# A change to a kernel

A Trainium2 kernel in Tile for eight cores. Each change is traced through the code before it is run; then its result is given, and at the end why.

## The reference

~~~python
import numpy as np
import jax
import jax.numpy as jnp
def _softmax(x, axis=-1):
    return jax.nn.softmax(x, axis=axis)
def _gelu(x):
    return jax.nn.gelu(x, approximate=True)
def _silu(x):
    return jax.nn.silu(x)
def _sigmoid(x):
    return jax.nn.sigmoid(x)
def _layernorm(x, axis=-1, eps=1e-05):
    m = jnp.mean(x, axis=axis, keepdims=True)
    v = jnp.var(x, axis=axis, keepdims=True)
    return (x - m) / jnp.sqrt(v + eps)
def _scatter_add(tgt, idx, src, axis=0):
    return tgt.at[idx].add(src)
def _segment_sum(src, seg, n):
    return jax.ops.segment_sum(src, seg, n)
kernel_name = 'mk_seq_postln_d1_jaxref_r8_803af0'
def setup_float32(seed: int=0):
    np.random.seed(seed)
    _w = jnp.asarray
    def _L0_attn_setup():
        import jax, jax.numpy as jnp
        import numpy as np
        NUM_HEADS = 16
        HIDDEN = 128
        HEAD_DIM = HIDDEN // NUM_HEADS
        def _rope_cos_sin(S, head_dim):
            inv = 1.0 / 10000.0 ** (jnp.arange(0, head_dim, 2, dtype=jnp.float32) / head_dim)
            t = jnp.arange(S, dtype=jnp.float32)
            ang = jnp.outer(t, inv)
            return (jnp.cos(ang), jnp.sin(ang))
        def _apply_rope(x, cos, sin):
            B, S, nh, hd = x.shape
            xr = x[..., 0::2]
            xi = x[..., 1::2]
            c = cos[None, :, None, :]
            s = sin[None, :, None, :]
            or_ = xr * c - xi * s
            oi_ = xr * s + xi * c
            return jnp.stack([or_, oi_], axis=-1).reshape(B, S, nh, hd)
        key = jax.random.key(0)
        k1, k2, k3, k4, k5 = jax.random.split(key, 5)
        std = 1.0 / np.sqrt(HIDDEN)
        return {'x': jax.random.normal(k1, (2, 256, HIDDEN), dtype=jnp.float32), 'wq': jax.random.normal(k2, (HIDDEN, HIDDEN), dtype=jnp.float32) * std, 'wk': jax.random.normal(k3, (HIDDEN, HIDDEN), dtype=jnp.float32) * std, 'wv': jax.random.normal(k4, (HIDDEN, HIDDEN), dtype=jnp.float32) * std, 'wo': jax.random.normal(k5, (HIDDEN, HIDDEN), dtype=jnp.float32) * std}
    _L0_attn_in = _L0_attn_setup()
    def _L0_ffn_setup():
        import jax, jax.numpy as jnp
        import numpy as np
        key = jax.random.key(0)
        kx, kw = jax.random.split(key)
        x = jax.random.normal(kx, (32, 512, 128), dtype=jnp.float32)
        weight = jax.random.normal(kw, (128, 128), dtype=jnp.float32) * 0.01
        return {'x': x, 'weight': weight}
    _L0_ffn_in = _L0_ffn_setup()
    _d = {'L0_attn_x': _L0_attn_in['x'], 'L0_attn_wq': _L0_attn_in['wq'], 'L0_attn_wk': _L0_attn_in['wk'], 'L0_attn_wv': _L0_attn_in['wv'], 'L0_attn_wo': _L0_attn_in['wo'], 'L0_ffn_weight': _L0_ffn_in['weight']}
    _x0 = _d['L0_attn_x']
    _d['L0_attn_x'] = jax.random.normal(jax.random.fold_in(jax.random.key(0), 1), (16, 512, 128), dtype=_x0.dtype)
    del _x0
    return _d
def reference_float32(L0_attn_x, L0_attn_wq, L0_attn_wk, L0_attn_wv, L0_attn_wo, L0_ffn_weight):
    def _L0_attn_ref(x, wq, wk, wv, wo):
        import jax, jax.numpy as jnp
        import numpy as np
        NUM_HEADS = 16
        HIDDEN = 128
        HEAD_DIM = HIDDEN // NUM_HEADS
        def _rope_cos_sin(S, head_dim):
            inv = 1.0 / 10000.0 ** (jnp.arange(0, head_dim, 2, dtype=jnp.float32) / head_dim)
            t = jnp.arange(S, dtype=jnp.float32)
            ang = jnp.outer(t, inv)
            return (jnp.cos(ang), jnp.sin(ang))
        def _apply_rope(x, cos, sin):
            B, S, nh, hd = x.shape
            xr = x[..., 0::2]
            xi = x[..., 1::2]
            c = cos[None, :, None, :]
            s = sin[None, :, None, :]
            or_ = xr * c - xi * s
            oi_ = xr * s + xi * c
            return jnp.stack([or_, oi_], axis=-1).reshape(B, S, nh, hd)
        B, S, H = x.shape
        nh, hd = (NUM_HEADS, HEAD_DIM)
        xq = jnp.einsum('bsh,oh->bso', x, wq).reshape(B, S, nh, hd)
        xk = jnp.einsum('bsh,oh->bso', x, wk).reshape(B, S, nh, hd)
        xv = jnp.einsum('bsh,oh->bso', x, wv).reshape(B, S, nh, hd)
        cos, sin = _rope_cos_sin(S, hd)
        xq = _apply_rope(xq.astype(jnp.float32), cos, sin).astype(x.dtype)
        xk = _apply_rope(xk.astype(jnp.float32), cos, sin).astype(x.dtype)
        scores = jnp.einsum('bqhd,bkhd->bhqk', xq, xk) / np.sqrt(hd)
        probs = jax.nn.softmax(scores.astype(jnp.float32), axis=-1).astype(xq.dtype)
        out = jnp.einsum('bhqk,bkhd->bqhd', probs, xv).reshape(B, S, nh * hd)
        return jnp.einsum('bso,ho->bsh', out, wo)
    def _L0_ffn_ref(x, weight):
        import jax, jax.numpy as jnp
        import numpy as np
        b_weight = jnp.sign(weight)
        return jnp.einsum('bsi,oi->bso', x, b_weight)
    x = L0_attn_x
    x = _layernorm(x + _L0_attn_ref(x, L0_attn_wq, L0_attn_wk, L0_attn_wv, L0_attn_wo), axis=-1)
    x = _layernorm(x + _L0_ffn_ref(x, L0_ffn_weight), axis=-1)
    return x
_drawn_inputs = setup_float32
def setup_float32(seed=0):
    import zlib
    import numpy as np
    out = dict(_drawn_inputs(seed))
    spreads = {}
    factors = {}
    for name, (base, spread) in spreads.items():
        noise = np.random.default_rng([zlib.crc32(name.encode()), seed]).standard_normal(out[name].shape)
        drawn = base * np.exp(spread * noise) if base else spread * noise
        out[name] = jnp.asarray(drawn.astype(out[name].dtype))
    for name, factor in factors.items():
        out[name] = (out[name] * factor).astype(out[name].dtype)
    return out
def setup_inputs():
    return {k: jnp.asarray(v).astype(jnp.bfloat16) for k, v in setup_float32(0).items()}
def reference(**inputs):
    out = reference_float32(**{k: v.astype(jnp.float32) for k, v in inputs.items()})
    return jax.tree.map(lambda v: v.astype(jnp.bfloat16), out)
~~~

## The kernel

This version passes the check below. Lines that stand in the diff are not repeated here, as marked.

~~~python
import ml_dtypes
import numpy as np
import concourse.bass as bass
# ... lines 4 to 261 stand in the diff
~~~

## The check

Each version is built for the chip and then run in the instruction-level simulator with its race detector on. The run must end, and the outputs must be finite and agree with the reference within bounds. A version can fail by a data race, a semaphore race, a deadlock, NaN or inf, wrong values, a read of memory that it has not written, or a refusal by the build. The simulator fills memory that was never written with NaN and refuses most reads of bytes that still belong to an earlier tile. Tile gives a tile its slot at its first write; tiles of one tag take their slots in the order in which the code first writes them, while other ready work may be reordered; a deadlock over slots is found when the kernel is built.

## Change 1, to the kernel above

~~~diff
--- before.py
+++ after.py
@@ -4,258 +4,394 @@
 from concourse import mybir
 F32 = mybir.dt.float32
 BF16 = mybir.dt.bfloat16
+I32 = mybir.dt.int32
 ALU = mybir.AluOpType
 ACTF = mybir.ActivationFunctionType
+AX = mybir.AxisListType
+ENG = mybir.EngineType
 S = 512
 H = 128
 NH = 16
 HD = 8
 EPS = 1e-5
-QB = 256
-NBLK = 4
-BANKS = 32
 GRP = 3
+BLOCKS = [(0, 0, 256), (0, 256, 256), (1, 0, 256), (1, 256, 128), (1, 384, 128)]
+GUARD_G = 8
+LIMIT = 70.0
 def input_shard_spec():
     return {"L0_attn_x": (("core_a", "core_b", "hbm"), None, None)}
 def _consts():
-    ident = np.eye(128, dtype=np.float32)
-    swap = np.zeros((128, 128), np.float32)
-    for j in range(128):
-        swap[j ^ 1, j] = 1.0
-    cen = ident - 1.0 / 128.0
-    sel = np.zeros((128, 4, 128), np.float32)
-    for j in range(4):
-        for a in range(4):
-            sel[32 * j + a, a, :] = 1.0
     o = np.arange(128)
     inv = 1.0 / 10000.0 ** (np.arange(0, HD, 2, dtype=np.float32) / HD)
     ang = np.outer(inv[(o % HD) // 2], np.arange(S, dtype=np.float32))
     cos = np.cos(ang)
     sin = np.sin(ang) * np.where(o % 2 == 0, -1.0, 1.0)[:, None]
     kmask = np.zeros((128, 4), np.float32)
+    hsum = np.zeros((128, NH), np.float32)
     for r in range(128):
         kmask[r, (r % 32) // 8] = 1.0
-    a = np.concatenate([ident, swap, kmask, cen], axis=1)
-    b = np.concatenate([cos, sin], axis=1)
-    c = sel.reshape(128, 512)
-    bf = lambda v: np.ascontiguousarray(v.astype(ml_dtypes.bfloat16))
-    return bf(a), bf(b), bf(c)
+        hsum[r, r // 8] = 1.0
+    bf = lambda v: np.ascontiguousarray(np.concatenate(v, axis=1).astype(ml_dtypes.bfloat16))
+    return bf([cos[:, :256], sin[:, :256], kmask, hsum]), bf([cos[:, 256:], sin[:, 256:]])
 def kernel(tc, ins, outs):
     nc = tc.nc
     x, wq, wk, wv, wo, wf = (ins[k] for k in ("L0_attn_x", "L0_attn_wq", "L0_attn_wk", "L0_attn_wv", "L0_attn_wo", "L0_ffn_weight"))
     out = outs[0]
-    ca, cb, ccst = _consts()
-    ca_d = nc.inline_tensor(ca, "cst_a")
-    cb_d = nc.inline_tensor(cb, "cst_b")
-    cc_d = nc.inline_tensor(ccst, "cst_c")
+    c0, c1 = _consts()
+    c0_d = nc.inline_tensor(c0, "cst_0")
+    c1_d = nc.inline_tensor(c1, "cst_1")
+    scale = float(1.0 / np.sqrt(HD))
     with (
         tc.sbuf_pool(name="cst", bufs=1) as cst,
         tc.sbuf_pool(name="work", bufs=2) as work,
-        tc.sbuf_pool(name="pp", bufs=6) as pp,
+        tc.sbuf_pool(name="pp", bufs=GUARD_G + 6) as pp,
         tc.psum_pool(name="ps", bufs=2) as ps,
         tc.psum_pool(name="pacc", bufs=1) as pacc,
         tc.psum_pool(name="pm", bufs=1) as pm,
+        tc.manual_schedule(engines={ENG.PE, ENG.Activation, ENG.DVE, ENG.SP}),
     ):
-        ca_t = cst.tile([128, ca.shape[1]], BF16, name="ca_t")
-        cb_t = cst.tile([128, 2, S], BF16, name="cb_t")
-        sel_t = cst.tile([128, 4, 128], BF16, name="sel_t")
+        c0_t = cst.tile([128, c0.shape[1]], BF16, name="c0_t")
+        c1_t = cst.tile([128, c1.shape[1]], BF16, name="c1_t")
         w_t = {n: cst.tile([128, 128], BF16, name=f"w_{n}") for n in ("q", "k", "v", "o", "f")}
         x_t = cst.tile([128, 2, 4, H], BF16, name="x_t")
-        nc.sync.dma_start(out=w_t["q"][:], in_=wq[:, :])
-        nc.scalar.dma_start(out=ca_t[:], in_=ca_d[:, :])
         nc.sync.dma_start(out=x_t[:, 0], in_=x[0].rearrange("(p t) h -> p t h", t=4))
         nc.scalar.dma_start(out=w_t["k"][:], in_=wk[:, :])
-        nc.sync.dma_start(out=cb_t[:], in_=cb_d[:, :].rearrange("p (c s) -> p c s", c=2))
-        nc.scalar.dma_start(out=w_t["v"][:], in_=wv[:, :])
-        nc.sync.dma_start(out=sel_t[:], in_=cc_d[:, :].rearrange("p (c s) -> p c s", c=4))
+        nc.sync.dma_start(out=w_t["q"][:], in_=wq[:, :])
+        nc.scalar.dma_start(out=c0_t[:], in_=c0_d[:, :])
+        nc.sync.dma_start(out=w_t["v"][:], in_=wv[:, :])
+        nc.sync.dma_start(out=c1_t[:], in_=c1_d[:, :])
         nc.sync.dma_start(out=x_t[:, 1], in_=x[1].rearrange("(p t) h -> p t h", t=4))
         nc.sync.dma_start(out=w_t["o"][:], in_=wo[:, :])
         nc.sync.dma_start(out=w_t["f"][:], in_=wf[:, :])
-        ident = ca_t[:, 0:128]
-        swap = ca_t[:, 128:256]
-        kmask = ca_t[:, 256:260]
-        cen = ca_t[:, 260:388]
-        negm = cst.tile([128, 2, S], BF16, name="negm")
+        tabs = [[c0_t[:, 0:256], c0_t[:, 256:512]], [c1_t[:, 0:256], c1_t[:, 256:512]]]
+        kmask = c0_t[:, 512:516]
+        hsum = c0_t[:, 516:532]
+        ident_t = cst.tile([128, 128], BF16, name="ident_t")
+        swap_t = cst.tile([128, 128], BF16, name="swap_t")
+        ones_t = cst.tile([128, 128], BF16, name="ones_t")
+        warm = cst.tile([128, 1], BF16, name="warm")
+        nhalf = cst.tile([128, 2], F32, name="nhalf")
         vpad = cst.tile([128, 2, 4, NH, 32], BF16, name="vpad")
-        nc.gpsimd.memset(negm[:], 0.0)
-        nc.gpsimd.memset(vpad[:, 0], 0.0)
-        nc.gpsimd.memset(vpad[:, 1], 0.0)
+        onT_slow = cst.tile([128, 2, S], BF16, name="onT_slow")
+        ident, swap = ident_t[:], swap_t[:]
+        nc.gpsimd.memset(ones_t[:], 1.0)
+        nc.gpsimd.affine_select(out=ident_t[:], in_=ones_t[:], compare_op=ALU.is_equal, fill=0.0, base=0, pattern=[[-1, 128]], channel_multiplier=1)
+        nc.vector.memset(warm[:], 0.0)
+        nc.scalar.activation(warm[:], warm[:], ACTF.Exp)
+        iv = ident_t[:].rearrange("p (i two) -> p i two", two=2)
+        sv = swap_t[:].rearrange("p (i two) -> p i two", two=2)
+        nc.vector.tensor_copy(out=sv[:, :, 0], in_=iv[:, :, 1])
+        nc.vector.tensor_copy(out=sv[:, :, 1], in_=iv[:, :, 0])
+        nc.gpsimd.memset(nhalf[:], -0.5)
         vp = vpad[:].rearrange("p b k (g i) c -> p (b k) g i c", i=2)
-        nc.gpsimd.memset(vp[:, :, :, 0, 16:17], 1.0)
-        nc.gpsimd.memset(vp[:, :, :, 1, 24:25], 1.0)
+        for b in range(2):
+            nc.gpsimd.memset(vpad[:, b], 0.0)
+            nc.gpsimd.memset(vp[:, 4 * b:4 * b + 4, :, 0, 16:17], 1.0)
+            nc.gpsimd.memset(vp[:, 4 * b:4 * b + 4, :, 1, 24:25], 1.0)
+        nc.gpsimd.memset(onT_slow[:], 0.0)
         wT = cst.tile([128, 5, 128], BF16, name="wT")
         xT = cst.tile([128, 2, S], BF16, name="xT")
         st = ps.tile([128, GRP, 1024], BF16, name="st", tag="S")
-        for n, (w, m) in enumerate((("q", ident), ("q", swap), ("k", ident), ("k", swap))):
-            nc.tensor.transpose(st[:, 0, n * 128:(n + 1) * 128], w_t[w][:], m)
         for t in range(4):
             nc.tensor.transpose(st[:, 1, t * 128:(t + 1) * 128], x_t[:, 0, t], ident)
-        nc.tensor.transpose(st[:, 2, 0:128], w_t["v"][:], ident)
-        nc.scalar.copy(out=wT[:, 0:4], in_=st[:, 0, 0:512].rearrange("p (n c) -> p n c", n=4))
-        nc.vector.tensor_copy(out=xT[:, 0].rearrange("h (p t) -> h t p", t=4), in_=st[:, 1, 0:512].rearrange("h (t p) -> h t p", t=4))
-        nc.scalar.copy(out=wT[:, 4], in_=st[:, 2, 0:128])
+        for n, (w, m) in enumerate((("k", ident), ("k", swap), ("q", ident), ("q", swap))):
+            nc.tensor.transpose(st[:, (0, 0, 2, 2)[n], (n % 2) * 128:(n % 2 + 1) * 128], w_t[w][:], m)
+        def xT_half(b, hf, src):
+            nc.vector.tensor_copy(out=xT[:, b].rearrange("h (p t) -> h t p", t=4)[:, :, 64 * hf:64 * hf + 64], in_=src.rearrange("h (t p) -> h t p", t=4)[:, :, 64 * hf:64 * hf + 64])
+        xT_half(0, 0, st[:, 1, 0:512])
+        nc.scalar.copy(out=wT[:, 0:2], in_=st[:, 0, 0:256].rearrange("p (n c) -> p n c", n=2))
+        nc.scalar.copy(out=wT[:, 2:4], in_=st[:, 2, 0:256].rearrange("p (n c) -> p n c", n=2))
+        xT_half(0, 1, st[:, 1, 0:512])
         q_t = cst.tile([128, 2, S], BF16, name="q_t")
         k_t = cst.tile([128, 2, S], BF16, name="k_t")
         kz = cst.tile([128, 4, 2, S], BF16, name="kz")
-        cos, sin = cb_t[:, 0], cb_t[:, 1]
-        def rope(dst, pa, pb):
-            t1 = work.tile([128, S], BF16, name="t1")
-            t2 = work.tile([128, S], BF16, name="t2")
-            nc.vector.tensor_mul(t1[:], pa, cos)
-            nc.vector.tensor_mul(t2[:], pb, sin)
-            nc.vector.tensor_add(dst, t1[:], t2[:])
-        def vproj(b, pv):
-            for kt in range(4):
-                nc.tensor.matmul(pv[:, kt * 128:(kt + 1) * 128], lhsT=xT[:, b, kt * 128:(kt + 1) * 128], rhs=wT[:, 4], start=True, stop=True)
-            for kt in range(4):
-                for i in range(2):
-                    src = pv[:, kt * 128:(kt + 1) * 128].rearrange("p (g i d) -> p g i d", i=2, d=8)[:, :, i]
-                    dst = vpad[:, b, kt].rearrange("p (g i) c -> p g i c", i=2)[:, :, i, 8 * i:8 * i + 8]
-                    nc.vector.tensor_copy(out=dst, in_=src)
+        sq = cst.tile([128, 2, 2, S], BF16, name="sq")
+        def mask(b, hf, a):
+            sl = slice(hf * 256, hf * 256 + 256)
+            nc.vector.tensor_scalar(kz[:, a, b, sl], k_t[:, b, sl], kmask[:, a:a + 1], None, ALU.mult)
+        h0 = slice(0, 256)
         pj = ps.tile([128, GRP, S], F32, name="pj", tag="S")
         pk = pm.tile([128, S], F32, name="pk", tag="M")
-        nc.tensor.matmul(pj[:, 0], lhsT=wT[:, 2], rhs=xT[:, 0], start=True, stop=True)
-        nc.tensor.matmul(pj[:, 1], lhsT=wT[:, 3], rhs=xT[:, 0], start=True, stop=True)
-        nc.tensor.matmul(pj[:, 2], lhsT=wT[:, 0], rhs=xT[:, 0], start=True, stop=True)
-        nc.tensor.matmul(pk[:], lhsT=wT[:, 1], rhs=xT[:, 0], start=True, stop=True)
-        rope(k_t[:, 0], pj[:, 0], pj[:, 1])
-        nc.vector.tensor_scalar(kz[:, 0, 0], k_t[:, 0], kmask[:, 0:1], None, ALU.mult)
-        rope(q_t[:, 0], pj[:, 2], pk[:])
-        for a in range(1, 4):
-            nc.vector.tensor_scalar(kz[:, a, 0], k_t[:, 0], kmask[:, a:a + 1], None, ALU.mult)
-        pv = pm.tile([128, S], F32, name="pv", tag="M")
-        vproj(0, pv)
-        def late_setup():
-            xs = pm.tile([128, 1024], BF16, name="xs", tag="M")
-            for t in range(4):
-                nc.tensor.transpose(xs[:, t * 128:(t + 1) * 128], x_t[:, 1, t], ident)
-            nc.vector.tensor_copy(out=xT[:, 1].rearrange("h (p t) -> h t p", t=4), in_=xs[:, 0:512].rearrange("h (t p) -> h t p", t=4))
-            for dst, n in ((k_t, 2), (q_t, 0)):
-                t1 = work.tile([128, S], BF16, name="t1")
-                t2 = work.tile([128, S], BF16, name="t2")
-                for m, t, tab in ((n, t1, cos), (n + 1, t2, sin)):
-                    pa = pm.tile([128, S], F32, name="pa", tag="M")
-                    nc.tensor.matmul(pa[:], lhsT=wT[:, m], rhs=xT[:, 1], start=True, stop=True)
-                    nc.vector.tensor_mul(t[:], pa[:], tab)
-                nc.vector.tensor_add(dst[:, 1], t1[:], t2[:])
-            for a in range(4):
-                nc.vector.tensor_scalar(kz[:, a, 1], k_t[:, 1], kmask[:, a:a + 1], None, ALU.mult)
-            pv = pm.tile([128, S], F32, name="pv1", tag="M")
-            vproj(1, pv)
+        ev = work.tile([128, 2, 256], BF16, name="ev")
+        ta = work.tile([128, 2, 256], BF16, name="ta")
+        tb = work.tile([128, 2, 256], BF16, name="tb")
+        nc.tensor.matmul(pj[:, 0, 0:256], lhsT=wT[:, 0], rhs=xT[:, 0, h0], start=True, stop=True)
+        nc.tensor.matmul(pj[:, 1, 0:256], lhsT=wT[:, 1], rhs=xT[:, 0, h0], start=True, stop=True)
+        nc.tensor.matmul(pj[:, 2, 0:256], lhsT=wT[:, 2], rhs=xT[:, 0, h0], start=True, stop=True)
+        nc.tensor.matmul(pk[:, 0:256], lhsT=wT[:, 3], rhs=xT[:, 0, h0], start=True, stop=True)
+        nc.scalar.copy(out=ev[:, 0], in_=pj[:, 1, 0:256])
+        nc.scalar.copy(out=ev[:, 1], in_=pk[:, 0:256])
+        nc.vector.tensor_mul(ta[:, 0], pj[:, 0, 0:256], tabs[0][0])
+        nc.vector.tensor_mul(tb[:, 0], ev[:, 0], tabs[0][1])
+        nc.vector.tensor_mul(ta[:, 1], pj[:, 2, 0:256], tabs[0][0])
+        nc.vector.tensor_add(k_t[:, 0, h0], ta[:, 0], tb[:, 0])
+        nc.vector.tensor_mul(tb[:, 1], ev[:, 1], tabs[0][1])
+        mask(0, 0, 0)
+        nc.vector.tensor_add(q_t[:, 0, h0], ta[:, 1], tb[:, 1])
+        mask(0, 0, 1)
+        def rope_half(dst, n, b, hf):
+            sl = slice(hf * 256, hf * 256 + 256)
+            pa = pm.tile([128, 2, 256], F32, name="pa", tag="M")
+            for m in range(2):
+                nc.tensor.matmul(pa[:, m], lhsT=wT[:, n + m], rhs=xT[:, b, sl], start=True, stop=True, skip_group_check=True)
+            t1 = work.tile([128, 2, 256], BF16, name="t1")
+            for m in range(2):
+                nc.vector.tensor_mul(t1[:, m], pa[:, m], tabs[hf][m])
+            nc.vector.tensor_add(dst[:, b, sl], t1[:, 0], t1[:, 1])
+        def squares(b):
+            nc.gpsimd.tensor_tensor(out=sq[:, 0, b], in0=q_t[:, b], in1=q_t[:, b], op=ALU.mult)
+            nc.gpsimd.tensor_tensor(out=sq[:, 1, b], in0=k_t[:, b], in1=k_t[:, b], op=ALU.mult)
+        def wv_t():
+            t = pm.tile([128, 1024], BF16, name="wvp", tag="M")
+            nc.tensor.transpose(t[:, 0:128], w_t["v"][:], ident)
+            nc.vector.tensor_copy(out=wT[:, 4], in_=t[:, 0:128])
+        def x1_t():
+            t = pm.tile([128, 1024], BF16, name="xp", tag="M")
+            for i in range(4):
+                nc.tensor.transpose(t[:, i * 128:(i + 1) * 128], x_t[:, 1, i], ident)
+            xT_half(1, 0, t[:, 0:512])
+            xT_half(1, 1, t[:, 0:512])
+        def vproj(b):
+            pv = pm.tile([128, S], F32, name="pv", tag="M")
+            for kt in range(4):
+                nc.tensor.matmul(pv[:, kt * 128:(kt + 1) * 128], lhsT=xT[:, b, kt * 128:(kt + 1) * 128], rhs=wT[:, 4], start=True, stop=True, skip_group_check=True)
+            for i in range(2):
+                src = pv[:].rearrange("p (g i d) -> p g i d", i=2, d=8)[:, :, i]
+                dst = vpad[:, b].rearrange("p k (g i) c -> p (k g) i c", i=2)[:, :, i, 8 * i:8 * i + 8]
+                nc.vector.tensor_copy(out=dst, in_=src)
         r1 = cst.tile([128, 2, 128], BF16, name="r1")
         r2 = cst.tile([128, 2, 128], BF16, name="r2")
-        def ffn_setup():
+        mT = cst.tile([128, 128], BF16, name="mT")
+        def ffn_a():
             s1 = work.tile([128, 128], BF16, name="s1")
             s2 = work.tile([128, 128], BF16, name="s2")
-            mT = work.tile([128, 128], BF16, name="mT")
             nc.gpsimd.tensor_single_scalar(s1[:], w_t["f"][:], 0.0, ALU.is_gt)
             nc.gpsimd.tensor_single_scalar(s2[:], w_t["f"][:], 0.0, ALU.is_lt)
             nc.gpsimd.tensor_tensor(out=s1[:], in0=s1[:], in1=s2[:], op=ALU.subtract)
             nc.gpsimd.tensor_tensor(out=mT[:], in0=s1[:], in1=ident, op=ALU.add)
+        mm = cst.tile([128, 128], BF16, name="mm")
+        def ffn_b():
             pt = pm.tile([128, 1024], BF16, name="pt", tag="M")
             nc.tensor.transpose(pt[:, 0:128], mT[:], ident)
-            mm = work.tile([128, 128], BF16, name="mm")
             nc.vector.tensor_copy(out=mm[:], in_=pt[:, 0:128])
+            nc.vector.tensor_scalar(r1[:, 1], ident, -1.0 / 128.0, None, ALU.add)
+        def ffn_c():
             pg = pm.tile([128, S], F32, name="pg", tag="M")
-            nc.tensor.matmul(pg[:, 0:128], lhsT=cen, rhs=mm[:], start=True, stop=True)
+            nc.tensor.matmul(pg[:, 0:128], lhsT=r1[:, 1], rhs=mm[:], start=True, stop=True)
             nc.vector.tensor_copy(out=r1[:, 0], in_=pg[:, 0:128])
-            nc.vector.tensor_copy(out=r1[:, 1], in_=ident)
+        def ffn_d():
             ph = pm.tile([128, S], F32, name="ph", tag="M")
             nc.tensor.matmul(ph[:, 0:256], lhsT=w_t["o"][:], rhs=r1[:].rearrange("p a c -> p (a c)"), start=True, stop=True)
             nc.vector.tensor_copy(out=r2[:].rearrange("p a c -> p (a c)"), in_=ph[:, 0:256])
-        seq = [(blk, a, kp, j) for blk in range(NBLK) for a in range(4) for kp in range(2) for j in range(4)]
+        gst = {}
+        def guard_a():
+            pn = pm.tile([128, 2, 8, NH], F32, name="pn", tag="M")
+            for n in range(2):
+                for t in range(8):
+                    nc.tensor.matmul(pn[:, n, t], lhsT=sq[:, n, t // 4, (t % 4) * 128:(t % 4 + 1) * 128], rhs=hsum, start=True, stop=True, skip_group_check=True)
+            nm = work.tile([128, 2, NH], BF16, name="nm")
+            nc.vector.tensor_reduce(out=nm[:], in_=pn[:].rearrange("p n t h -> p n h t"), axis=AX.X, op=ALU.max)
+            gst["nm"] = nm
+        def guard_b():
+            pt = pm.tile([128, 2, 128], BF16, name="gt", tag="M")
+            for n in range(2):
+                nc.tensor.transpose(pt[0:NH, n], gst["nm"][:, n], ident)
+            m2 = work.tile([128, 2], F32, name="m2")
+            nc.vector.tensor_reduce(out=m2[0:NH], in_=pt[0:NH], axis=AX.X, op=ALU.max)
+            m1 = work.tile([128, 1], F32, name="m1")
+            big = work.tile([128, 1], BF16, name="big")
+            nc.vector.tensor_tensor(out=m1[0:NH], in0=m2[0:NH, 0:1], in1=m2[0:NH, 1:2], op=ALU.mult)
+            nc.vector.tensor_scalar(m1[0:NH], m1[0:NH], (LIMIT / scale) ** 2, None, ALU.is_le)
+            nc.vector.tensor_scalar(big[0:NH], m1[0:NH], -1.0, 1.0, ALU.mult, ALU.add)
+            gst["big"] = big
+        flag = cst.tile([1, 1], I32, name="flag")
+        def guard_c():
+            pf = pm.tile([128, S], F32, name="pf", tag="M")
+            nc.tensor.matmul(pf[0:1, 0:1], lhsT=gst["big"][0:NH], rhs=ones_t[0:NH, 0:1], start=True, stop=True)
+            nc.vector.tensor_copy(out=flag[:], in_=pf[0:1, 0:1])
+        def slow_softmax():
+            qs = cst.tile([128, 128], BF16, name="sl_q")
+            ks = cst.tile([128, 4, S], BF16, name="sl_k")
+            vs = cst.tile([128, 4, NH, 32], BF16, name="sl_v")
+            pq = cst.tile([128, S], BF16, name="sl_p")
+            pqT = cst.tile([128, 4, 128], BF16, name="sl_pT")
+            mx = cst.tile([128, 1], F32, name="sl_m")
+            sm = cst.tile([128, NH], F32, name="sl_s")
+            on = cst.tile([128, 128], BF16, name="sl_on")
+            with tc.For_i(0, 8, 1) as it:
+                qf = q_t[:].rearrange("p b s -> p (b s)")
+                nc.vector.tensor_copy(out=qs[:], in_=qf[:, bass.ds(it * 128, 128)])
+                bi = it // 4
+                nc.vector.tensor_copy(out=ks[:], in_=kz[:].rearrange("p a b s -> p b a s")[:, bass.ds(bi, 1)].rearrange("p b a s -> p (b a) s"))
+                nc.vector.tensor_copy(out=vs[:].rearrange("p k h c -> p (k h c)"), in_=vpad[:].rearrange("p b k h c -> p b (k h c)")[:, bass.ds(bi, 1)].rearrange("p b f -> p (b f)"))
+                av = pacc.tile([128, 128], F32, name="sl_av", tag="A")
+                for h in range(NH):
+                    j, a = h // 4, h % 4
+                    rows = slice(32 * j, 32 * j + 32)
+                    sp = ps.tile([128, GRP, 512], F32, name="sl_sp", tag="S")
+                    nc.tensor.matmul(sp[:, 0], lhsT=qs[rows, :], rhs=ks[rows, a], start=True, stop=True)
+                    nc.vector.tensor_reduce(out=mx[:], in_=sp[:, 0], axis=AX.X, op=ALU.max)
+                    nc.vector.tensor_scalar(mx[:], mx[:], -scale, None, ALU.mult)
+                    nc.scalar.activation(pq[:], sp[:, 0], ACTF.Exp, bias=mx[:], scale=scale, accum_out=sm[:, h:h + 1])
+                    pt = pm.tile([128, 4, 128], BF16, name="sl_pt", tag="M")
+                    for kt in range(4):
+                        nc.tensor.transpose(pt[:, kt], pq[:, kt * 128:(kt + 1) * 128], ident)
+                    nc.vector.tensor_copy(out=pqT[:], in_=pt[:])
+                    c = 8 * (a % 2)
+                    for kt in range(4):
+                        nc.tensor.matmul(av[:, 8 * h:8 * h + 8], lhsT=pqT[:, kt], rhs=vs[:, kt, h, c:c + 8], start=kt == 0, stop=kt == 3, skip_group_check=True)
+                nc.vector.reciprocal(sm[:], sm[:])
+                nc.vector.tensor_mul(on[:].rearrange("p (h d) -> p h d", d=8), av[:].rearrange("p (h d) -> p h d", d=8), sm[:].unsqueeze(2).to_broadcast([128, NH, 8]))
+                pt = pm.tile([128, 1024], BF16, name="sl_ot", tag="M")
+                nc.tensor.transpose(pt[:, 0:128], on[:], ident)
+                nc.vector.tensor_copy(out=onT_slow[:].rearrange("p b s -> p (b s)")[:, bass.ds(it * 128, 128)], in_=pt[:, 0:128])
+            nc.vector.memset(q_t[:], 0.0)
+            for p in ptiles.values():
+                nc.vector.memset(p[:], 1.0)
+            for b in range(2):
+                for i in range(2):
+                    nc.vector.memset(vpad[:, b].rearrange("p k (g i) c -> p (k g) i c", i=2)[:, :, i, 8 * i:8 * i + 8], 0.0)
+        def guard():
+            fv = nc.values_load(flag[0:1, 0:1], min_val=0, max_val=NH)
+            with tc.If(fv > 0):
+                slow_softmax()
+        seq = []
+        quads = []
+        for blk, (b, q0, qn) in enumerate(BLOCKS):
+            nk = 512 // qn
+            order = [(a, kp) for kp in range(4 // nk) for a in range(4)] if blk == 0 else [(a, kp) for a in range(4) for kp in range(4 // nk)]
+            for a, kp in order:
+                quads.append((blk, a, kp, len(seq)))
+                seq += [(blk, a, kp, j) for j in range(4)]
         groups = [seq[i:i + GRP] for i in range(0, len(seq), GRP)]
         ptiles = {}
         acc = {}
-        scale = float(1.0 / np.sqrt(HD))
         def scores(g):
             sp = ps.tile([128, GRP, 512], F32, name="sp", tag="S")
             p = pp.tile([128, GRP, 512], BF16, name="p", tag="P")
             grp = groups[g]
-            for c, (blk, a, kp, j) in enumerate(grp):
-                b, q0 = blk // 2, (blk % 2) * QB
-                rows = slice(32 * j, 32 * j + 32)
-                nc.tensor.matmul(sp[:, c].rearrange("p (k q) -> p k q", k=2), lhsT=sel_t[rows, a], rhs=negm[rows, b, q0:q0 + QB].unsqueeze(1).to_broadcast([32, 2, QB]), start=True, stop=False, skip_group_check=True)
-            for h in range(2):
+            for h in range(4):
                 for c, (blk, a, kp, j) in enumerate(grp):
-                    b, q0 = blk // 2, (blk % 2) * QB
+                    b, q0, qn = BLOCKS[blk]
+                    nk = 512 // qn
+                    if h >= nk:
+                        continue
                     rows = slice(32 * j, 32 * j + 32)
-                    kt = 2 * kp + h
-                    nc.tensor.matmul(sp[:, c, h * QB:(h + 1) * QB], lhsT=kz[rows, a, b, kt * 128:(kt + 1) * 128], rhs=q_t[rows, b, q0:q0 + QB], start=False, stop=True, skip_group_check=True)
+                    kt = nk * kp + h
+                    nc.tensor.matmul(sp[:, c, h * qn:(h + 1) * qn], lhsT=kz[rows, a, b, kt * 128:(kt + 1) * 128], rhs=q_t[rows, b, q0:q0 + qn], start=True, stop=True, skip_group_check=True)
             n = len(grp)
             nc.scalar.activation(p[:, 0:n], sp[:, 0:n], ACTF.Exp, scale=scale)
             ptiles[g] = p
-        def av(g):
-            p = ptiles.pop(g)
-            done = None
-            for h in range(2):
-                for c, (blk, a, kp, j) in enumerate(groups[g]):
-                    if blk not in acc:
-                        acc[blk] = pacc.tile([128, 2, QB], F32, name="acc", tag="A")
-                    b = blk // 2
-                    kt = 2 * kp + h
-                    nc.tensor.matmul(acc[blk][32 * j:32 * j + 32, a // 2], lhsT=vpad[:, b, kt, 4 * j + a], rhs=p[:, c, h * QB:(h + 1) * QB], start=(a % 2 == 0 and kt == 0), stop=(a % 2 == 1 and kt == 3), skip_group_check=True, tile_position=(0, 32 * j))
-                    if (a, kt, j) == (3, 3, 3):
-                        done = blk
-            if done is not None:
-                post(done)
-        def post(blk):
-            b, q0 = blk // 2, (blk % 2) * QB
-            av_s = work.tile([128, 2, QB], BF16, name="av_s")
-            for p in range(2):
-                nc.vector.tensor_copy(out=av_s[:, p], in_=acc[blk][:, p])
-            tok = pm.tile([128, 2, 2, 128], BF16, name="tok", tag="M")
-            for t in range(2):
+        later = []
+        def av(quad, g):
+            blk, a, kp, first = quad
+            b, q0, qn = BLOCKS[blk]
+            nk = 512 // qn
+            if blk not in acc:
+                acc[blk] = pacc.tile([128, 2, qn], F32, name="acc", tag="A")
+            for h in range(nk):
+                kt = nk * kp + h
+                for j in range(4):
+                    p = ptiles[(first + j) // GRP]
+                    nc.tensor.matmul(acc[blk][32 * j:32 * j + 32, a // 2], lhsT=vpad[:, b, kt, 4 * j + a], rhs=p[:, (first + j) % GRP, h * qn:(h + 1) * qn], start=(a % 2 == 0 and kt == 0), stop=(a % 2 == 1 and kt == 3), skip_group_check=True, tile_position=(0, 32 * j))
+            if quad is quads[-1] or quads[quads.index(quad) + 1][0] != blk:
+                post(blk, g)
+        def post(blk, g):
+            b, q0, qn = BLOCKS[blk]
+            T = qn // 128
+            last = blk == len(BLOCKS) - 1
+            av_s = work.tile([128, 2, qn], BF16, name="av_s")
+            tk = {}
+            def s_a():
                 for p in range(2):
-                    nc.tensor.transpose(tok[:, t, p], av_s[:, p, t::2], ident)
-            tv = tok[:].rearrange("q t p (j c) -> q (t p j) c", j=4)
-            rec = work.tile([128, 16, 2], F32, name="rec")
-            nc.vector.reciprocal(rec[:], tv[:, :, 16:32:8])
-            on = work.tile([128, 2, 4, 2, 2, 8], BF16, name="on")
-            for t in range(2):
-                for p in range(2):
-                    nc.vector.tensor_mul(on[:, t, :, p], tok[:, t, p].rearrange("q (j c) -> q j c", j=4)[:, :, 0:16].rearrange("q j (i d) -> q j i d", i=2), rec[:].rearrange("q (t p j) i -> q t p j i", t=2, p=2)[:, t, p].unsqueeze(3).to_broadcast([128, 4, 2, 8]))
-            onT_p = pm.tile([128, 2, 128], BF16, name="onT_p", tag="M")
-            for t in range(2):
-                nc.tensor.transpose(onT_p[:, t], on[:, t].rearrange("q j p i d -> q (j p i d)"), ident)
-            onT = work.tile([128, 2, 128], BF16, name="onT")
-            nc.vector.tensor_copy(out=onT[:], in_=onT_p[:])
-            u = pm.tile([128, 2, 2, 128], F32, name="u", tag="M")
-            for t in range(2):
-                o2 = u[:, t].rearrange("p a c -> p (a c)")
-                nc.tensor.matmul(o2, lhsT=xT[:, b, q0 + t:q0 + QB:2], rhs=r1[:].rearrange("p a c -> p (a c)"), start=True, stop=False, skip_group_check=True)
-                nc.tensor.matmul(o2, lhsT=onT[:, t], rhs=r2[:].rearrange("p a c -> p (a c)"), start=False, stop=True, skip_group_check=True)
-            st6 = work.tile([128, 4, 6], F32, name="st6")
-            mv = work.tile([128, 4, 2], F32, name="mv")
-            for n in range(4):
-                nc.vector.bn_stats(st6[:, n], u[:, n // 2, n % 2])
-            for n in range(4):
-                nc.vector.bn_aggr(mv[:, n], st6[:, n])
-            m4 = mv[:].rearrange("p (t a) s -> p t a s", a=2)
-            vv = work.tile([128, 2], F32, name="vv")
-            rs = work.tile([128, 2], F32, name="rs")
-            nc.vector.tensor_scalar(vv[:], m4[:, :, 1, 1], EPS, EPS, ALU.add, ALU.mult)
-            nc.vector.tensor_tensor(out=vv[:], in0=vv[:], in1=m4[:, :, 0, 1], op=ALU.add)
-            nc.scalar.activation(rs[:], vv[:], ACTF.Ln)
-            nc.scalar.activation(rs[:], rs[:], ACTF.Exp, scale=-0.5)
-            res = cst.tile([128, 2, 128], BF16, name=f"res{blk}")
-            for t in range(2):
-                nc.vector.tensor_scalar(res[:, t], u[:, t, 0], mv[:, 2 * t, 0:1], rs[:, t:t + 1], ALU.subtract, ALU.mult)
-            every = cst.tile([128, 8, 256], BF16, name=f"every{blk}")
-            with tc.collective(replica_groups=[list(range(8))], shared_outs=[every[:]], sems=1) as cc:
-                (recv,) = cc.sems
-                inc = cc.remote_dma_broadcast_einops(every[:], res[:].rearrange("p t c -> p (t c)"), remote_sem=recv, repeat="R p f -> S p R f")
-                cc.wait_inc(recv, inc, acquire=[every[:]])
-            ov = out.rearrange("(r b) (k p t) h -> b k p r (t h)", b=2, k=2, p=128)
-            nc.sync.dma_start(out=ov[b, q0 // QB], in_=every[:])
-        lag = 2
-        for g in range(len(groups)):
+                    nc.vector.tensor_copy(out=av_s[:, p], in_=acc[blk][:, p])
+            def s_b():
+                tok = pm.tile([128, T, 2, 128], BF16, name="tok", tag="M")
+                for t in range(T):
+                    for p in range(2):
+                        nc.tensor.transpose(tok[:, t, p], av_s[:, p, t::T], ident)
+                tv = tok[:].rearrange("q t p (j c) -> q (t p j) c", j=4)
+                rec = work.tile([128, 8 * T, 2], F32, name="rec")
+                nc.vector.reciprocal(rec[:], tv[:, :, 16:32:8])
+                on = work.tile([128, T, 4, 2, 2, 8], BF16, name="on")
+                for t in range(T):
+                    for p in range(2):
+                        nc.vector.tensor_mul(on[:, t, :, p], tok[:, t, p].rearrange("q (j c) -> q j c", j=4)[:, :, 0:16].rearrange("q j (i d) -> q j i d", i=2), rec[:].rearrange("q (t p j) i -> q t p j i", t=T, p=2)[:, t, p].unsqueeze(3).to_broadcast([128, 4, 2, 8]))
+                tk["on"] = on
+            def s_d():
+                onT_p = pm.tile([128, T, 128], BF16, name="onT_p", tag="M")
+                for t in range(T):
+                    nc.tensor.transpose(onT_p[:, t], tk["on"][:, t].rearrange("q j p i d -> q (j p i d)"), ident)
+                onT = work.tile([128, T, 128], BF16, name="onT")
+                nc.vector.tensor_tensor(out=onT[:], in0=onT_p[:], in1=onT_slow[:, b, q0:q0 + qn].rearrange("o (p t) -> o t p", t=T), op=ALU.add)
+                tk["onT"] = onT
+            def s_e():
+                u = pm.tile([128, T, 2, 128], F32, name="u", tag="M")
+                for t in range(T):
+                    o2 = u[:, t].rearrange("p a c -> p (a c)")
+                    nc.tensor.matmul(o2, lhsT=xT[:, b, q0 + t:q0 + qn:T], rhs=r1[:].rearrange("p a c -> p (a c)"), start=True, stop=False, skip_group_check=True)
+                    nc.tensor.matmul(o2, lhsT=tk["onT"][:, t], rhs=r2[:].rearrange("p a c -> p (a c)"), start=False, stop=True, skip_group_check=True)
+                st6 = work.tile([128, 2 * T, 6], F32, name="st6")
+                mv = work.tile([128, 2 * T, 2], F32, name="mv")
+                for n in range(2 * T):
+                    nc.vector.bn_stats(st6[:, n], u[:, n // 2, n % 2])
+                for n in range(2 * T):
+                    nc.vector.bn_aggr(mv[:, n], st6[:, n])
+                m4 = mv[:].rearrange("p (t a) s -> p t a s", a=2)
+                vv = work.tile([128, T], F32, name="vv")
+                rs = work.tile([128, T], F32, name="rs")
+                nc.vector.tensor_scalar(vv[:], m4[:, :, 1, 1], EPS, EPS, ALU.add, ALU.mult)
+                nc.vector.tensor_tensor(out=vv[:], in0=vv[:], in1=m4[:, :, 0, 1], op=ALU.add)
+                nc.gpsimd.tensor_tensor(out=rs[:], in0=vv[:], in1=nhalf[:, 0:T], op=ALU.pow)
+                tk["f"] = (u, mv, rs)
+            def s_f():
+                u, mv, rs = tk["f"]
+                res = cst.tile([128, T, 128], BF16, name=f"res{blk}")
+                for t in range(T):
+                    nc.vector.tensor_scalar(res[:, t], u[:, t, 0], mv[:, 2 * t, 0:1], rs[:, t:t + 1], ALU.subtract, ALU.mult)
+                every = cst.tile([128, 8, T * 128], BF16, name=f"every{blk}")
+                with tc.collective(replica_groups=[list(range(8))], shared_outs=[every[:]], sems=1) as cc:
+                    (recv,) = cc.sems
+                    inc = cc.remote_dma_broadcast_einops(every[:], res[:].rearrange("p t c -> p (t c)"), remote_sem=recv, repeat="R p f -> S p R f")
+                    cc.wait_inc(recv, inc, acquire=[every[:]])
+                ov = out.rearrange("(r b) s h -> b s r h", b=2)[b, q0:q0 + qn].rearrange("(p t) r h -> p r t h", t=T)
+                nc.sync.dma_start(out=ov, in_=every[:].rearrange("p r (t h) -> p r t h", t=T))
+            s_a()
+            for d, f in ((1, s_b), (2, s_d), (3, s_e), (4, s_f)):
+                later.append((g + d, f))
+        fills = {
+            0: [lambda: rope_half(k_t, 0, 0, 1), lambda: mask(0, 0, 2), lambda: mask(0, 0, 3)],
+            1: [lambda: [mask(0, 1, a) for a in range(4)], lambda: rope_half(q_t, 2, 0, 1), wv_t],
+            2: [x1_t, lambda: squares(0)],
+            3: [lambda: rope_half(k_t, 0, 1, 0), lambda: rope_half(k_t, 0, 1, 1)],
+            4: [lambda: rope_half(q_t, 2, 1, 0), lambda: rope_half(q_t, 2, 1, 1), lambda: squares(1)],
+            5: [lambda: vproj(0), lambda: [mask(1, h, a) for h in range(2) for a in range(4)]],
+            6: [lambda: vproj(1), ffn_a],
+            7: [guard_a],
+            8: [guard_b],
+            9: [guard_c],
+            13: [ffn_b],
+            14: [ffn_c],
+            15: [ffn_d],
+        }
+        quads.sort(key=lambda t: t[:3])
+        todo = list(quads)
+        G = len(groups)
+        for g in range(G):
             scores(g)
-            if g == 1:
-                late_setup()
-            if g == 4:
-                ffn_setup()
-            if g >= lag:
-                av(g - lag)
-        for g in range(len(groups) - lag, len(groups)):
-            av(g)
+            for f in fills.get(g, ()):
+                f()
+            if g == GUARD_G + 2:
+                guard()
+            for it in [i for i in later if i[0] <= g]:
+                later.remove(it)
+                it[1]()
+            if g >= GUARD_G + 2:
+                if todo and (todo[0][3] + 3) // GRP <= g - 2:
+                    av(todo.pop(0), g)
+        while todo:
+            av(todo.pop(0), G)
+            while later:
+                later.pop(0)[1]()
+        while later:
+            later.pop(0)[1]()
~~~

### Trace

1. The hunk, in order.
   - Constants: identity, swap, centring and selector leave DRAM. `c0` holds cos, sin, `kmask`, `hsum` for the first half; `c1` holds cos, sin for the second. `BLOCKS` becomes five.
   - Pools: `pp` goes to 14 slots; `tc.manual_schedule` is opened for PE, Activation, DVE, SP.
   - Setup: on-chip `ident_t`, `swap_t`, `ones_t`, `nhalf`, `onT_slow`; weight order in `wT` swapped; half-width rope.
   - Scores: the `negm` matmul is removed; each score matmul has `start=True`.
   - New guard: `sq`, `pn`, `gt`, `pf`, `flag`, `tc.If`, `slow_softmax`.
   - AV runs by quads, `post` is split into deferred stages, `rs` becomes a GpSimd pow, and there are five collectives.

2. Constants. Column counts: 256+256+4+16 = 532, so `c0_t[:, 512:516]` is `kmask` and `516:532` is `hsum`. `c1` has 512 columns. For identity, `affine_select` computes p − i and keeps the one where it equals zero. `sv[:, :, 0]` takes odd identity columns: swap[2i+1, 2i] = 1, matching the removed `swap[j ^ 1, j]`. `ones_t` is written before it is read, in the line above. Closed by those lines.

3. Does the new `wT` order match its readers? Transposes run k, k-swap, q, q-swap into `st[:, 0]` and `st[:, 2]`, copied to `wT[:, 0:2]` and `wT[:, 2:4]`. Startup: `pj[:,0]` and `pj[:,1]` are k and k-swap; `pj[:,2]` and `pk` are q and q-swap. `ta[:,0]+tb[:,0]` gives k and `ta[:,1]+tb[:,1]` gives q. Later calls use `rope_half(k_t, 0, ...)` and `rope_half(q_t, 2, ...)`. They agree. `wT[:, 4]` is written in fill 1; `vproj` first runs in fill 5.

4. Are half-width reads ever ahead of their writes? Block 0 visits kp 0 for a = 0..3, then kp 1.
   - Group 0 is units 0–2, a = 0, key tiles 0 and 1, query half 0: written at startup.
   - Group 1 touches a = 1, masked at startup. Group 2 reaches a = 2 (unit 8), masked in fill 0.
   - Unit 12 (a = 3) is in group 4. Unit 16 (kp 1) is in group 5; half 1 is roped in fill 0 and masked in fill 1.
   - Block 1 starts at unit 32, group 10; its q half is fill 1.
   - Block 2 starts at unit 64, group 21; batch 1 is complete after fill 5.
   `squares(0)` is fill 2 and `squares(1)` is fill 4, each after its q and k. `guard_a` at 7 follows both. Closed.

5. PSUM space: `ps` takes 2 × 3 banks, `pacc` one, `pm` one: 8 of 8. `pn` is 2·8·16·4 = 1024 bytes; `pa` and `u` at T = 2 are 2048 bytes. Every M tile fits a bank.

6. Do the repeated starts lose sums? The Trainium skill's PSUM page states that `first_mm` clears written-bits over the bank and the written quadrants, but not data. Score matmuls are single complete products, at disjoint columns, so cleared bits do not matter. The same holds for `pa`, `pn`, `pv`. Within one `sp` tile, score bank `c` is written from only one row group j, so different row tiles do not share a bank there.
   For `acc`, the start is at `a % 2 == 0 and kt == 0`. The a = 2 start clears bits of the a = 0, 1 half too; that half must be finished. `quads.sort(key=lambda t: t[:3])` gives a order, so a = 1, kt = 3 precedes a = 2. Each j has its own quadrant. Closed.

7. Can the P slots deadlock? 128 units make 43 groups; the last holds two. AV starts at g = 10, one quad per trip. Sorted block 0 firsts are 0, 16, 4, 20, 8, 24, 12, 28, consumed at g = 10..17.
   - p(14) takes the slot of p(0): units 0–2, consumed at 10.
   - p(15) takes the slot of p(1): units 3–5, last at 12.
   - p(16) takes the slot of p(6): units 18–20, last at 13.
   - p(18) takes the slot of p(2): units 6–8, last at 14. p(19) takes the slot of p(3): units 9–11, last at 14.
   Afterwards quad i is read near g = 10 + i; for example p(30) takes the slot of p(16), whose last unit 50 is quad 12, read at g = 22. The readiness test first delays quad 24: (96+3)//3 = 33, so g = 35. Quads 30 and 31 fall in the drain, when no new P tile is written. No cycle.

8. Is the single M slot trapped while `u` is live? `u` is written in `s_e` and last read in `s_f`, one trip later. Block posts are at 17, 25, 33, 39 and the drain. Their `s_e`/`s_f` trips are 20/21, 28/29, 36/37, 42/drain. Fills end at 15 and no other stage of a different block lies between. In the drain, quad 30 precedes the leftover `s_f`; it writes `acc`, not M, and block 3's `s_a` has already read the old `acc`. Closed.

9. Guard arithmetic. `pn` rows are tokens, columns heads. `nm` is the maximum over eight token tiles; transposes give [16, 128] each for q and k; `m2` is [16, 2]. The product bound is tested against (70/scale)². `big` is zero when safe. The [16,1] by [16,1] matmul counts unsafe heads into `flag`. With q and k elements of about unit variance and 8 dimensions, squared norms around 30 give a logit bound near 10, far below 70. The slow branch is therefore not taken, and unshifted exponentials stay finite. The old code also shifted by zero.

10. Would the slow branch corrupt live tiles or stop the build? `guard()` runs after `scores(10)` and before the first `av`, so `ptiles` holds exactly 11 live tiles. Its S, A and M tiles are used within it; no `acc` exists yet and no `u` is live. The operands are of legal widths: `sl_sp` writes 512 columns to one bank and `sl_av` 512 bytes. How the builder treats the branch under `manual_schedule` is not shown; this remains residual risk.

11. Post algebra. `r1[:, 1]` is ident − 1/128: 127/128 and −1/128 are exact in bf16. It is symmetric, so it serves as the former `cen` in `ffn_c`, and centring leaves the variance unchanged. `r1` and `r2` end at trip 15; `s_e` starts at 20. Tokens `t::T` put token q0 + T·q + t on partition q, and `"(p t) r h -> p r t h"` stores it there, for T = 2 and T = 1.

12. GpSimd operands: `vv`, `nhalf`, `sq`, `s1`, `mT` are all SBUF, as the GpSimd engine page of the Trainium skill requires by denying PSUM. `vv` is positive, so pow −0.5 equals the former Ln and Exp pair. The Trainium skill does not say whether pow is accepted there. `onT` takes one PSUM and one SBUF input, within the one-PSUM-input limit. `onT_slow` is zeroed before that read.

13. Collectives: each block has its own `res`, `every` and `recv`, and waits with `acquire` before the output DMA. The new blocks follow the same protocol with separate buffers, so no increment is shared by name.

14. Weighing. No certain fault was found. The riskiest new access is the wholesale reuse of P slots after the long AV delay; the sorted consumption in step 7 closes it. What remains is builder acceptance of the branch, the dynamic slices and pow. The forecast is a pass.

Verdict before the run: it passes the check (chance of passing: 77 in 100).

### Result

The version passed the check.

## Why change 1 passed

A near version gave wrong values:

~~~text
AssertionError: relative error 3.210132e-02 > 2e-2
assert 0.03210132018761248 < 0.02
~~~

From that version to this one:

~~~diff
--- before.py
+++ after.py
@@ -375,4 +375,5 @@
             15: [ffn_d],
         }
+        quads.sort(key=lambda t: t[:3])
         todo = list(quads)
         G = len(groups)
~~~

It holds because one line puts block 0's AV work in accumulation order: `quads.sort(key=lambda t: t[:3])`. Block 0 scores run kp outside a. In that order AV would do a = 0, 1, 2, 3 at kp 0, then again at kp 1.

Both halves of `acc` (`[128, 2, qn]` fp32, 2 × 256 × 4 = 2048 bytes) share one bank. The start is raised at `a % 2 == 0 and kt == 0`, so a = 2 starts in the quadrant that a = 0 and 1 use. The deciding rule is from the Trainium skill's PSUM page: a first matmul clears the written-bits of the whole bank in its quadrants, keeping the data, and a later matmul without it overwrites where the bit is clear.

Unsorted, a = 0 at kt = 2 would overwrite half 0, discarding the kt 0 and 1 sums of a = 0 and a = 1. Those heads would attend only to keys 256 to 511. The ones columns lose their sums too, so the softmax still normalizes: finite, moderately wrong numbers in block 0, which fits `relative error 3.210132e-02 > 2e-2`. The near version differs by that line alone. Sorted, a = 1 ends at kt = 3 before a = 2 starts.

On a chip. No chip run of this version is shown, and a pass in the simulator leaves that open.

The trace in hindsight. The forecast was right. Step 6 decided it: it names the bank-wide clearing of bits and the sort that lets a = 0 and 1 finish first.

Step 14 misplaces the risk and the sort's part in "the sorted consumption in step 7 closes it", said of P-slot reuse: the reuse does not depend on the sort. Unsorted quads are read in production order, 0, 4, 8 and on, so p(0) is still free after trip 10 and p(1) after trip 11, one trip sooner than sorted. The near version ended with values rather than a deadlock. What the sort protects is the sum in `acc`.

The pass settles the doubts of steps 10 and 12 about the build: the branch, its dynamic slices and pow were accepted. The slow branch's results are not run, as step 9's estimate keeps the flag at zero.

To carry over. When a change reorders the work feeding PSUM accumulations that share a bank and quadrant, list the start flags in issue order and check that every earlier group there has finished before the next start.
